# A change to a kernel

A Trainium2 kernel in Tile. Each change is traced through the code before it is run; then its result is given, and at the end why.

## The kernel

This version passes the check below. Parts that the changes do not touch are left out, as marked.

~~~python
import math
from collections import deque
from contextlib import ExitStack
import concourse.bass as bass
import concourse.tile as tile
from concourse import mybir
from concourse.masks import make_identity
from concourse._compat import with_exitstack
F32 = mybir.dt.float32
BF16 = mybir.dt.bfloat16
I32 = mybir.dt.int32
AF = mybir.ActivationFunctionType
ALU = mybir.AluOpType
AX = mybir.AxisListType
PSUM = bass.MemoryType.PSUM
P = 128
D = 128
TPG = 4
GT = TPG * P
LN_EPS = 1e-5
FP4_BLOCK = 16
TIE_DOWN = 1.0 - 2.0**-22
ROUND_HALF = 1.5 * 2.0**22
EXP_BITS = 0x7F800000
MASKED = -1e30
class Steps:
    def __init__(self):
        self.todo = deque()
        self.n = 0
    def add(self, gen):
        self.todo.append(gen)
    def step(self):
        while self.todo:
            try:
                next(self.todo[0])
                return True
            except StopIteration:
                self.todo.popleft()
        return False
    def drain(self):
        while self.step():
            pass
@with_exitstack
def adaln_two_layers(ctx: ExitStack, tc: tile.TileContext, ins, out: bass.AP):
    nc = tc.nc
    X = ins["L0_attn_X"].flatten_outer_dims()
    NTOK = X.shape[0]
    NG = NTOK // GT
    NB = ins["L0_c"].shape[0]
    HID0 = ins["L0_ffn_w_gate"].shape[0]
    HCH = [(c, min(P, HID0 - c)) for c in range(0, HID0, P)]
    NBLK0 = HID0 // FP4_BLOCK
    NEXP = ins["L1_ffn_gate_w"].shape[0]
    ACTIVE = NEXP - 4
    HID1 = ins["L1_ffn_w1"].shape[2]
    NCH = ACTIVE * HID1 // P
    HEADS, G, C = 16, 16, 8
    HPT = P // HEADS
    NPOS = HEADS * G
    SCALE0 = 1.0 / math.sqrt(D)
    SCALE1 = 1.0 / math.sqrt(2.0 * D)
    const = ctx.enter_context(tc.tile_pool(name="const", bufs=1))
    xpool = ctx.enter_context(tc.tile_pool(name="xres", bufs=1))
    ln = ctx.enter_context(tc.tile_pool(name="ln", bufs=3))
    def const_load(name, src, shape):
        t = const.tile(shape, F32, tag=name, name=name)
        nc.sync.dma_start(t, src)
        return t
    mod_in = ctx.enter_context(ExitStack())
    mp = mod_in.enter_context(tc.tile_pool(name="mod", bufs=1))
    mps = mod_in.enter_context(tc.tile_pool(name="modps", bufs=2, space=PSUM))
    def mod_load(name, src, shape):
        t = mp.tile(shape, F32, tag=name, name=name)
        nc.sync.dma_start(t, src)
        return t
    c_sb = [mod_load(f"c{l}", ins[f"L{l}_c"], [NB, D]) for l in range(2)]
    wmod_sb = [mod_load(f"wmod{l}", ins[f"L{l}_wmod"], [D, 6 * D]) for l in range(2)]
    xg = []
    for g in range(NG):
        xg.append(xpool.tile([P, TPG, D], F32, tag=f"x{g}", name=f"x{g}"))
    def load_x(g):
        nc.sync.dma_start(xg[g], X[g * GT : (g + 1) * GT, :].rearrange("(i p) d -> p i d", p=P))
    load_x(0)
# ... lines 84 to 92 left out
    for which in ("gate", "up"):
        t = const.tile([P, len(HCH), D], F32, tag=f"wraw{which}", name=f"wraw{which}")
        for ci, (c0, cn) in enumerate(HCH):
            nc.sync.dma_start(t[:cn, ci, :], ins[f"L0_ffn_w_{which}"][c0 : c0 + cn, :])
        ffn_raw[which] = t
    ffn_raw["down"] = const_load("wrawdown", ins["L0_ffn_w_down"], [D, HID0])
    wqkv = const_load("wqkv", ins["L1_attn_qkv_kernel"], [D, 3 * D])
    bqkv = const_load("bqkv", ins["L1_attn_qkv_bias"][0].partition_broadcast(P), [P, 3 * D])
    ident = const.tile([P, P], F32, tag="ident", name="ident")
    make_identity(nc, ident)
    mhalf = const.tile([P, TPG], F32, tag="mhalf", name="mhalf")
    nc.gpsimd.memset(mhalf, -0.5)
    modT = []
    for l in range(2):
        sc = mp.tile([NB, D], F32, tag=f"sc{l}", name=f"sc{l}")
        nc.scalar.activation(sc, c_sb[l], AF.Silu)
        pt = mps.tile([P, 512], F32, tag="mps", name=f"mps_t{l}")
        nc.tensor.transpose(pt[:, :NB], sc, ident[:NB, :NB])
        scT = mp.tile([D, NB], F32, tag=f"scT{l}", name=f"scT{l}")
        nc.vector.tensor_copy(scT, pt[:, :NB])
        pm = mps.tile([P, 512], F32, tag="mps", name=f"mps_m{l}")
# ... lines 114 to 121 left out
        m = const.tile([D, 6, NB], F32, tag=f"mod{l}", name=f"mod{l}")
# ... lines 123 to 125 left out
        for k in (2, 5):
            mag = mp.tile([D, NB], F32, tag=f"mag{l}{k}", name=f"mag{l}{k}")
            nc.scalar.activation(mag, m[:, k, :], AF.Abs)
            nc.vector.tensor_scalar_max(mag, mag, 0.25)
            sgn = mp.tile([D, NB], F32, tag=f"sgn{l}{k}", name=f"sgn{l}{k}")
# ... lines 131 to 134 left out
    def layernorm(g, tag):
        x = xg[g]
        st = ln.tile([P, TPG, 6], F32, tag="st", name=f"st{tag}{g}")
        mv = ln.tile([P, TPG, 2], F32, tag="mv", name=f"mv{tag}{g}")
        for i in range(TPG):
            nc.vector.bn_stats(st[:, i, :], x[:, i, :])
            nc.vector.bn_aggr(mv[:, i, :], st[:, i, :])
        rstd = ln.tile([P, TPG], F32, tag="rstd", name=f"rstd{tag}{g}")
        nc.vector.tensor_scalar_add(rstd, mv[:, :, 1], LN_EPS)
        nc.gpsimd.tensor_tensor(rstd, rstd, mhalf, ALU.pow)
        xn = ln.tile([P, TPG, D], F32, tag="xn", name=f"xn{tag}{g}")
        for i in range(TPG):
            nc.vector.tensor_scalar(
                xn[:, i, :], x[:, i, :], mv[:, i, 0:1], rstd[:, i : i + 1], ALU.subtract, ALU.mult
            )
        return xn
    def transposed(ps, src):
        for i in range(TPG):
            nc.tensor.transpose(ps[:, i * P : (i + 1) * P], src(i), ident)
    def modulated(dst, ps, mod, k, g):
        for h in range(2):
            b = 2 * g + h
            nc.scalar.activation(
                dst[:, h * 256 : (h + 1) * 256],
                ps[:, h * 256 : (h + 1) * 256],
                AF.Identity,
                bias=mod[:, k, b : b + 1],
                scale=mod[:, k + 1, b : b + 1],
            )
    def gated(dst, src, mod, k, g):
        for h in range(2):
            b = 2 * g + h
            nc.scalar.activation(
                dst[:, h * 256 : (h + 1) * 256],
                src[:, h * 256 : (h + 1) * 256],
                AF.Copy,
                scale=mod[:, k, b : b + 1],
            )
    def spread(ps, col):
        nc.tensor.transpose(ps, col.to_broadcast([D, P]), ident)
    def run(preps, mains):
        for _ in preps(0):
            pass
        for g in range(len(xg)):
            ahead = Steps()
            if g + 1 < len(xg):
                ahead.add(preps(g + 1))
            for _ in mains(g):
                ahead.step()
            ahead.drain()
    with ExitStack() as ph:
        sb2 = ph.enter_context(tc.tile_pool(name="a_sb2", bufs=2))
        sb4 = ph.enter_context(tc.tile_pool(name="a_sb4", bufs=4))
        ps = ph.enter_context(tc.tile_pool(name="a_ps", bufs=4, space=PSUM))
        ps_s = ph.enter_context(tc.tile_pool(name="a_ps_s", bufs=2, space=PSUM))
        ps_t = ph.enter_context(tc.tile_pool(name="a_ps_t", bufs=2, space=PSUM))
        made = {}
        def a_prep(g):
            xn = layernorm(g, "a")
            yield
            pt = ps.tile([P, 512], F32, tag="ps", name=f"a_xt{g}")
            transposed(pt, lambda i: xn[:, i, :])
            hT = sb2.tile([D, GT], F32, tag="hT", name=f"a_hT{g}")
            modulated(hT, pt, modT[0], 0, g)
            yield
            pq = ps.tile([P, 512], F32, tag="ps", name=f"a_pq{g}")
            nc.tensor.matmul(pq, lhsT=wq, rhs=hT, start=True, stop=True)
            qT = sb2.tile([D, GT], F32, tag="qT", name=f"a_qT{g}")
            nc.vector.tensor_scalar_add(qT, pq, bq)
            pk = ps.tile([P, 512], F32, tag="ps", name=f"a_pk{g}")
            nc.tensor.matmul(pk, lhsT=wk, rhs=hT, start=True, stop=True)
            kT = sb2.tile([D, GT], F32, tag="kT", name=f"a_kT{g}")
            nc.scalar.activation(kT, pk, AF.Identity, bias=bk)
            yield
            pv = ps.tile([P, TPG, D], F32, tag="ps", name=f"a_pv{g}")
            for i in range(TPG):
                nc.tensor.matmul(pv[:, i, :], lhsT=hT[:, i * P : (i + 1) * P], rhs=wv, start=True, stop=True)
            v = sb2.tile([P, TPG, D], F32, tag="v", name=f"a_v{g}")
            nc.vector.tensor_tensor(v, pv, bv.unsqueeze(1).to_broadcast([P, TPG, D]), ALU.add)
            made[g] = qT, kT, v
        def a_main(g):
            qT, kT, v = made.pop(g)
            probs = []
            for h in range(2):
                s = ps_s.tile([P, 2, 256], F32, tag="s", name=f"a_s{g}_{h}")
# ... lines 220 to 227 left out
                nm = sb4.tile([P, 2], F32, tag="nm", name=f"a_nm{g}_{h}")
                nc.vector.tensor_reduce(nm, s, AX.X, ALU.max, negate=True)
                nc.vector.tensor_scalar_mul(nm, nm, SCALE0)
                p = sb4.tile([P, 2, 256], F32, tag="p", name=f"a_p{g}_{h}")
                sm = sb4.tile([P, 2], F32, tag="sm", name=f"a_sm{g}_{h}")
# ... lines 233 to 237 left out
                rs = sb4.tile([P, 2], F32, tag="rs", name=f"a_rs{g}_{h}")
# ... lines 239 to 243 left out
            av = ps.tile([P, 512], F32, tag="ps", name=f"a_av{g}")
            for h in range(2):
                pt = ps_t.tile([P, 2, 256], F32, tag="pt", name=f"a_pt{g}_{h}")
# ... lines 247 to 251 left out
                pT = sb4.tile([P, 2, 256], F32, tag="pT", name=f"a_pT{g}_{h}")
# ... lines 253 to 262 left out
            oT = sb2.tile([D, GT], F32, tag="oT", name=f"a_oT{g}")
            gated(oT, av, modT[0], 2, g)
            yield
            po = ps.tile([P, 512], F32, tag="ps", name=f"a_po{g}")
# ... lines 267 to 270 left out
    with ExitStack() as ph:
        wsb = ph.enter_context(tc.tile_pool(name="b_w", bufs=1))
        sb2 = ph.enter_context(tc.tile_pool(name="b_sb2", bufs=2))
        sb3 = ph.enter_context(tc.tile_pool(name="b_sb3", bufs=3))
        ps = ph.enter_context(tc.tile_pool(name="b_ps", bufs=4, space=PSUM))
        ps_g = ph.enter_context(tc.tile_pool(name="b_ps_g", bufs=2, space=PSUM))
        ps_u = ph.enter_context(tc.tile_pool(name="b_ps_u", bufs=2, space=PSUM))
        def fp4(pool, dst, src, n, p, tag, name):
            F = FP4_BLOCK
            sc = pool.tile([p, n], F32, tag=f"sc{tag}", name=f"sc{name}")
            nc.vector.tensor_reduce(sc, src, AX.X, ALU.max, apply_absolute_value=True)
            nc.vector.tensor_scalar(sc, sc, 1.0 / 6.0, 1e-12, ALU.mult, ALU.max)
            r = pool.tile([p, n], F32, tag=f"r{tag}", name=f"r{name}")
            nc.vector.reciprocal(r, sc)
            xn = pool.tile([p, n, F], F32, tag=f"xn{tag}", name=f"qx{name}")
# ... lines 286 to 288 left out
            k = pool.tile([p, n, F], F32, tag=f"k{tag}", name=f"qk{name}")
# ... lines 290 to 295 left out
        for which in ("gate", "up"):
            t = wsb.tile([D, HID0], F32, tag=f"w{which}T", name=f"w{which}T")
            pw = ps.tile([P, 512], F32, tag="ps", name=f"b_pw{which}")
            for ci, (c0, cn) in enumerate(HCH):
                wq4 = wsb.tile([P, D], F32, tag=f"wz{which}{ci}", name=f"wz{which}{ci}")
# ... lines 301 to 305 left out
        wq4 = wsb.tile([P, HID0], F32, tag="wzdown", name="wzdown")
        blocks = lambda a: a.rearrange("p (n f) -> p n f", f=FP4_BLOCK)
        fp4(sb2, blocks(wq4), blocks(ffn_raw["down"]), NBLK0, P, "wd", "wdown")
        wdT = wsb.tile([P, len(HCH), D], F32, tag="wdT", name="wdT")
        for ci, (c0, cn) in enumerate(HCH):
            pw = ps.tile([P, 512], F32, tag="ps", name=f"b_pwd{ci}")
            nc.tensor.transpose(pw[:cn, :D], wq4[:, c0 : c0 + cn], ident)
            nc.scalar.copy(wdT[:cn, ci, :], pw[:cn, :D])
        made, quantised = {}, {}
        def b_prep(g):
            xn = layernorm(g, "b")
            yield
            bc = ps.tile([P, 2, 2, D], F32, tag="ps", name=f"b_bc{g}")
# ... lines 319 to 321 left out
            hm = sb2.tile([P, TPG, D], F32, tag="hm", name=f"b_hm{g}")
# ... lines 323 to 331 left out
            hq = sb2.tile([P, TPG, D], F32, tag="hq", name=f"b_hq{g}")
# ... lines 333 to 335 left out
            pt = ps.tile([P, 512], F32, tag="ps", name=f"b_xt{g}")
            transposed(pt, lambda i: hq[:, i, :])
            hT = sb2.tile([D, GT], F32, tag="hT", name=f"b_hT{g}")
            nc.scalar.copy(hT, pt)
            made[g] = hT
        def b_main(g):
            hT = made.pop(g)
            hh = sb2.tile([P, TPG, HID0], F32, tag="hh", name=f"b_hh{g}")
            for i in range(TPG):
                tok = slice(i * P, (i + 1) * P)
                pg = ps_g.tile([P, 512], F32, tag="g", name=f"b_pg{g}_{i}")
                nc.tensor.matmul(pg[:, :HID0], lhsT=hT[:, tok], rhs=wT["gate"], start=True, stop=True)
                pu = ps_u.tile([P, 512], F32, tag="u", name=f"b_pu{g}_{i}")
                nc.tensor.matmul(pu[:, :HID0], lhsT=hT[:, tok], rhs=wT["up"], start=True, stop=True)
                sl = sb3.tile([P, HID0], F32, tag="sl", name=f"b_sl{g}_{i}")
# ... lines 351 to 353 left out
            hq2 = sb2.tile([P, TPG, HID0], F32, tag="hq2", name=f"b_hq2{g}")
# ... lines 355 to 362 left out
        def b_down(g):
            hq2 = quantised.pop(g)
            hq2T = sb2.tile([P, len(HCH), GT], F32, tag="hq2T", name=f"b_hq2T{g}")
            py = ps.tile([P, 512], F32, tag="ps", name=f"b_py{g}")
            for ci, (c0, cn) in enumerate(HCH):
                pt = ps.tile([P, 512], F32, tag="ps", name=f"b_pt{g}_{ci}")
# ... lines 369 to 375 left out
            oT = sb2.tile([D, GT], F32, tag="oT", name=f"b_oT{g}")
            gated(oT, py, modT[0], 5, g)
            po = ps.tile([P, 512], F32, tag="ps", name=f"b_po{g}")
# ... lines 379 to 383 left out
    dw = ctx.enter_context(tc.tile_pool(name="d_w", bufs=1))
    with ExitStack() as ph:
        one = ph.enter_context(tc.tile_pool(name="c_one", bufs=1))
        sb2 = ph.enter_context(tc.tile_pool(name="c_sb2", bufs=2))
        sb3 = ph.enter_context(tc.tile_pool(name="c_sb3", bufs=3))
        sb4 = ph.enter_context(tc.tile_pool(name="c_sb4", bufs=4))
        ps = ph.enter_context(tc.tile_pool(name="c_ps", bufs=1, space=PSUM))
        ps_s = ph.enter_context(tc.tile_pool(name="c_ps_s", bufs=3, space=PSUM))
        ps_o = ph.enter_context(tc.tile_pool(name="c_ps_o", bufs=1, space=PSUM))
        w1 = dw.tile([D, ACTIVE, HID1], F32, tag="w1", name="w1")
        nc.sync.dma_start(w1, ins["L1_ffn_w1"][:ACTIVE].rearrange("e d h -> d e h"))
        w3 = dw.tile([D, ACTIVE, HID1], F32, tag="w3", name="w3")
        nc.sync.dma_start(w3, ins["L1_ffn_w3"][:ACTIVE].rearrange("e d h -> d e h"))
        w2 = dw.tile([P, NCH, D], F32, tag="w2", name="w2")
        nc.sync.dma_start(
            w2, ins["L1_ffn_w2"][:ACTIVE].flatten_outer_dims().rearrange("(c p) d -> p c d", p=P)
        )
        wr = dw.tile([NEXP, D], F32, tag="wr", name="wr")
        nc.sync.dma_start(wr, ins["L1_ffn_gate_w"])
        L = 32
        R = 8
        NBK = TPG * 4
        NU = TPG * 2
        assert L == 2 * 2 * R and P == G * R == 4 * L
        identb = one.tile([P, P], BF16, tag="identb", name="identb")
        nc.vector.tensor_copy(identb, ident)
        pos = one.tile([P, G, R], F32, tag="pos", name="pos")
        nc.gpsimd.iota(
            pos, pattern=[[1, G], [G, R]], base=0, channel_multiplier=0, allow_small_or_imprecise_dtypes=True
        )
        posf = pos.rearrange("p g r -> p (g r)")
        pw = ps.tile([P, 512], F32, tag="ps", name="c_pos")
        nc.tensor.transpose(pw[:, :P], posf, ident)
        posp = one.tile([P, 1], F32, tag="posp", name="posp")
        nc.vector.tensor_copy(posp, pw[:, 0:1])
        mask_q = one.tile([P, 2, P], BF16, tag="mask_q", name="mask_q")
        mask_k = one.tile([P, 2, P], BF16, tag="mask_k", name="mask_k")
# ... lines 421 to 423 left out
        VS = C + 1
        toks = []
        for i in range(2):
            t = one.tile([P, G, 2, L], F32, tag=f"tok{i}", name=f"tok{i}")
# ... lines 428 to 431 left out
        made, outs = {}, {}
        def c_prep(g):
            xn = layernorm(g, "c")
            yield
            pt = ps.tile([P, 512], F32, tag="ps", name=f"c_xt{g}")
            transposed(pt, lambda i: xn[:, i, :])
            hT = sb2.tile([D, GT], F32, tag="hT", name=f"c_hT{g}")
            modulated(hT, pt, modT[1], 0, g)
            yield
            qkT = sb3.tile([P, 2, NBK, P], F32, tag="qkT", name=f"c_qkT{g}")
            qT, kT = qkT[:, 0, :, :], qkT[:, 1, :, :]
            v = sb3.tile([P, NBK, 4, L], F32, tag="v", name=f"c_v{g}")
            made[g] = qT, kT, v
            for i in range(TPG):
                pq = ps.tile([P, 512], F32, tag="ps", name=f"c_pq{g}_{i}")
                nc.tensor.matmul(
                    pq[:, : 3 * D], lhsT=hT[:, i * P : (i + 1) * P], rhs=wqkv, start=True, stop=True
                )
                split = lambda a: a.rearrange("p (g t c) -> p g t c", g=G, t=3)
                tok = toks[i % 2]
                src, bias = split(pq[:, : 3 * D]), split(bqkv)
                nc.vector.tensor_tensor(tok[:, :, 0, 0:C], src[:, :, 0, :], bias[:, :, 0, :], ALU.add)
                nc.vector.tensor_tensor(
                    tok[:, :, 1, 0 : 2 * VS].rearrange("p g (t c) -> p g t c", t=2)[:, :, :, 0:C],
                    src[:, :, 1:3, :], bias[:, :, 1:3, :], ALU.add,
                )
                for t in range(2):
                    nc.vector.transpose(
                        qkT[:, t, 4 * i : 4 * (i + 1), :].rearrange("p h (g r) -> p g h r", g=G),
                        tok[:, :, t, :],
                    )
                yield
                pt = ps.tile([P, 4, P], F32, tag="ps", name=f"c_pv{g}_{i}")
                for j in range(4):
                    nc.tensor.transpose(pt[:, j, :], kT[:, 4 * i + j, :], ident)
                nc.scalar.copy(v[:, 4 * i : 4 * (i + 1), :, :].rearrange("p j l c -> p j (l c)"), pt)
                yield
        def maxima(u):
            g, n = u
            qT, kT, _ = made[g]
            if n == 0:
                outs["mx", g] = sb2.tile([P, NU, 4, 3], F32, tag="mx", name=f"c_mx{g}")
            mx = outs["mx", g]
            s = [ps_s.tile([P, 2, 512], F32, tag="s", name=f"c_s{g}_{n}_{j}") for j in range(2)]
# ... lines 476 to 500 left out
        def spread_maxima(g):
            mx = outs.pop(("mx", g))
            qT = made[g][0]
            m = sb2.tile([P, 4, NU, 2], F32, tag="m", name=f"c_m{g}")
# ... lines 505 to 507 left out
            pt = ps.tile([P, 512], F32, tag="ps", name=f"c_pm{g}")
            nc.tensor.transpose(pt[: 4 * NBK, :P], m.rearrange("p l n b -> p (l n b)"), ident)
            mT = sb2.tile([4 * NBK, P], F32, tag="mT", name=f"c_mT{g}")
# ... lines 511 to 513 left out
        def probs(u):
            g, n = u
            qT, kT, _ = made[g]
            s = [ps_s.tile([P, 2, 512], F32, tag="s", name=f"c_t{g}_{n}_{j}") for j in range(2)]
# ... lines 518 to 537 left out
            for j in range(2):
                t = sb4.tile([P, 2, 384], F32, tag="p", name=f"c_p{g}_{n}_{j}")
# ... lines 540 to 542 left out
        def values(u, p):
# ... lines 544 to 547 left out
            if e == 0:
                outs["po"] = ps_o.tile([P, 512], F32, tag="po", name=f"c_po{g}_{i}")
# ... lines 550 to 563 left out
            if e == 1:
                if i == 0:
                    outs["o", g] = sb2.tile([P, TPG, G, L], F32, tag="o", name=f"c_o{g}")
# ... lines 567 to 570 left out
        def c_post(g):
            made.pop(g)
            o = outs.pop(("o", g))
            rs = sb2.tile([P, TPG, G], F32, tag="rs", name=f"c_rs{g}")
            nc.vector.reciprocal(rs, o[:, :, :, VS + C])
            a = sb2.tile([P, TPG, D], F32, tag="a", name=f"c_a{g}")
# ... lines 577 to 585 left out
            bc = ps.tile([P, 2, D], F32, tag="ps", name=f"c_bc{g}")
            for h in range(2):
                spread(bc[:, h, :], modT[1][:, 2, 2 * g + h : 2 * g + h + 1])
            per_batch = a.rearrange("p (b i) d -> p b i d", b=2)
            nc.vector.tensor_tensor(
                per_batch, per_batch, bc.unsqueeze(2).to_broadcast([P, 2, TPG // 2, D]), ALU.mult
            )
            nc.gpsimd.tensor_tensor(xg[g], xg[g], a, ALU.add)
        for _ in c_prep(0):
            pass
        LAG = NU + 2
        beside = Steps()
        units = [(g, n) for g in range(NG) for n in range(NU)]
        before = None
        for n in range(len(units) + LAG + 1):
            if n < len(units):
                if n % NU == 0:
                    beside.drain()
# ... lines 604 to 619 left out
    with ExitStack() as ph:
        one = ph.enter_context(tc.tile_pool(name="d_one", bufs=1))
        sb2 = ph.enter_context(tc.tile_pool(name="d_sb2", bufs=2))
        sb4 = ph.enter_context(tc.tile_pool(name="d_sb4", bufs=4))
        ps = ph.enter_context(tc.tile_pool(name="d_ps", bufs=2, space=PSUM))
        ps_g = ph.enter_context(tc.tile_pool(name="d_ps_g", bufs=2, space=PSUM))
        ps_u = ph.enter_context(tc.tile_pool(name="d_ps_u", bufs=2, space=PSUM))
        ps_y = ph.enter_context(tc.tile_pool(name="d_ps_y", bufs=2, space=PSUM))
        E = ACTIVE
        pw = ps.tile([P, 512], F32, tag="ps", name="d_pwr")
        nc.tensor.transpose(pw[:, :NEXP], wr, ident[:NEXP, :NEXP])
        wrT = one.tile([D, NEXP], F32, tag="wrT", name="wrT")
        nc.vector.tensor_copy(wrT, pw[:, :NEXP])
        later = one.tile([P, TPG, E], F32, tag="later", name="later")
        for e in range(E):
            nc.gpsimd.memset(later[:, :, e : e + 1], float(E - 1 - e))
        w1f = w1.rearrange("p e h -> p (e h)")
        w3f = w3.rearrange("p e h -> p (e h)")
        parts = []
        for c in range(NCH):
            lo, hi, here = c * P, (c + 1) * P, []
            while lo < hi:
                e = lo // HID1
                end = min(hi, (e + 1) * HID1)
                here.append((e, lo - c * P, end - c * P, lo == e * HID1, end == (e + 1) * HID1))
                lo = end
            parts.append(here)
        made = {}
        def d_prep(g):
            xn = layernorm(g, "d")
            yield
            pt = ps.tile([P, 512], F32, tag="ps", name=f"d_xt{g}")
            transposed(pt, lambda i: xn[:, i, :])
            hT = sb2.tile([D, GT], F32, tag="hT", name=f"d_hT{g}")
            modulated(hT, pt, modT[1], 3, g)
            yield
            pl = ps.tile([P, TPG, E], F32, tag="ps", name=f"d_pl{g}")
            for i in range(TPG):
                nc.tensor.matmul(
                    pl[:, i, :], lhsT=hT[:, i * P : (i + 1) * P], rhs=wrT[:, :E], start=True, stop=True
                )
            small = lambda n, w: sb2.tile([P, TPG, w], F32, tag=n, name=f"d_{n}{g}")
            per_token = lambda a: a.to_broadcast([P, TPG, E])
            mx, pr, z = small("mx", 1), small("pr", E), small("z", 1)
            nc.vector.tensor_reduce(mx, pl, AX.X, ALU.max)
            nc.vector.tensor_tensor(pr, pl, per_token(mx), ALU.subtract)
            nc.scalar.activation(pr, pr, AF.Exp)
            nc.vector.tensor_reduce(z, pr, AX.X, ALU.add)
            nc.vector.reciprocal(z, z)
            nc.vector.tensor_tensor(pr, pr, per_token(z), ALU.mult)
            yield
            rank = small("rank", E)
            nc.vector.tensor_copy(rank, later)
            for d in range(1, E):
                ge = small(f"ge{d}", E - d)
                nc.vector.tensor_tensor(ge, pr[:, :, : E - d], pr[:, :, d:], ALU.is_ge)
                nc.vector.tensor_tensor(rank[:, :, : E - d], rank[:, :, : E - d], ge, ALU.subtract)
                nc.vector.tensor_tensor(rank[:, :, d:], rank[:, :, d:], ge, ALU.add)
            cw = small("cw", E)
            nc.vector.scalar_tensor_tensor(cw, rank, 1.5, pr, ALU.is_lt, ALU.mult)
            tot = small("tot", 1)
            nc.vector.tensor_reduce(tot, cw, AX.X, ALU.add)
            nc.vector.reciprocal(tot, tot)
            nc.vector.tensor_tensor(cw, cw, per_token(tot), ALU.mult)
            yield
            cwb = sb2.tile([P, E, GT], F32, tag="cwb", name=f"d_cwb{g}")
            for e in range(E):
                pc = ps.tile([P, 512], F32, tag="ps", name=f"d_pc{g}_{e}")
                for i in range(TPG):
                    spread(pc[:, i * P : (i + 1) * P], cw[:, i, e : e + 1])
                nc.scalar.copy(cwb[:, e, :], pc)
                yield
            made[g] = hT, cwb
        def d_main(g):
            hT, cwb = made.pop(g)
            acc = sb2.tile([D, GT], F32, tag="acc", name=f"d_acc{g}")
            y = {}
            def down(c, h):
                for e, r0, r1, first, last in parts[c]:
                    if first:
                        y[e] = ps_y.tile([P, 512], F32, tag="y", name=f"d_y{g}_{e}")
                    nc.tensor.matmul(y[e], lhsT=w2[r0:r1, c, :], rhs=h[r0:r1, :], start=first, stop=last)
                    if last and e == 0:
                        nc.vector.tensor_tensor(acc, y[e], cwb[:, e, :], ALU.mult)
                    elif last:
                        t = sb2.tile([D, GT], F32, tag="wy", name=f"d_wy{g}_{e}")
                        nc.vector.tensor_tensor(t, y[e], cwb[:, e, :], ALU.mult)
                        nc.gpsimd.tensor_tensor(acc, acc, t, ALU.add)
            before = None
            for c in range(NCH):
                pg = ps_g.tile([P, 512], F32, tag="g", name=f"d_pg{g}_{c}")
                nc.tensor.matmul(pg, lhsT=w1f[:, c * P : (c + 1) * P], rhs=hT, start=True, stop=True)
                pu = ps_u.tile([P, 512], F32, tag="u", name=f"d_pu{g}_{c}")
                nc.tensor.matmul(pu, lhsT=w3f[:, c * P : (c + 1) * P], rhs=hT, start=True, stop=True)
                sl = sb4.tile([P, GT], F32, tag="sl", name=f"d_sl{g}_{c}")
                nc.scalar.activation(sl, pg, AF.Silu)
                h = sb4.tile([P, GT], F32, tag="h", name=f"d_h{g}_{c}")
                nc.vector.tensor_tensor(h, sl, pu, ALU.mult)
                if before is not None:
                    down(*before)
                before = c, h
                yield
            down(*before)
            gated(acc, acc, modT[1], 5, g)
            po = ps.tile([P, 512], F32, tag="ps", name=f"d_po{g}")
            transposed(po, lambda i: acc[:, i * P : (i + 1) * P])
            o = sb2.tile([P, TPG, D], F32, tag="o", name=f"d_o{g}")
            nc.vector.tensor_tensor(
                o.rearrange("p i d -> p (i d)"), xg[g].rearrange("p i d -> p (i d)"), po, ALU.add
            )
            nc.sync.dma_start(out[g * GT : (g + 1) * GT, :].rearrange("(i p) d -> p i d", p=P), o)
        run(d_prep, d_main)
_INS = [
    "L0_attn_X", "L0_attn_W_q", "L0_attn_W_k", "L0_attn_W_v", "L0_attn_b_q", "L0_attn_b_k", "L0_attn_b_v",
    "L0_ffn_w_gate", "L0_ffn_w_up", "L0_ffn_w_down", "L0_c", "L0_wmod",
    "L1_attn_qkv_kernel", "L1_attn_qkv_bias", "L1_ffn_gate_w", "L1_ffn_w1", "L1_ffn_w2", "L1_ffn_w3",
    "L1_c", "L1_wmod",
]
def kernel(**inputs):
# ... lines 739 to 745 left out
    for name in _INS:
        a = _np.ascontiguousarray(inputs[name])
        arrays[f"in_{name}_dram"] = a
        args[name] = nc.dram_tensor(
# ... lines 750 to 752 left out
    out = nc.dram_tensor("out_0_dram", shape, _mybir.dt.float32, kind="ExternalOutput").ap()
# ... lines 754 to 758 left out
~~~

## The check

Each version is built for the chip and then run in the instruction-level simulator with its race detector on. The run must end, and the outputs must be finite and agree with the reference within bounds. A version can fail by a data race, a semaphore race, a deadlock, NaN or inf, wrong values, a read of memory that it has not written, or a refusal by the build. The simulator fills memory that was never written with NaN and refuses most reads of bytes that still belong to an earlier tile. Tile gives a tile its slot at its first write; tiles of one tag take their slots in the order in which the code first writes them, while other ready work may be reordered; a deadlock over slots is found when the kernel is built.

## Change 1, to the kernel above

~~~diff
--- before.py
+++ after.py
@@ -9,6 +9,7 @@
 F32 = mybir.dt.float32
 BF16 = mybir.dt.bfloat16
 I32 = mybir.dt.int32
+U32 = mybir.dt.uint32
 AF = mybir.ActivationFunctionType
 ALU = mybir.AluOpType
 AX = mybir.AxisListType
@@ -53,7 +54,15 @@
     NEXP = ins["L1_ffn_gate_w"].shape[0]
     ACTIVE = NEXP - 4
     HID1 = ins["L1_ffn_w1"].shape[2]
-    NCH = ACTIVE * HID1 // P
+    NCH = 2 * HID1 // P
+    PAIRS = [(a, b) for a in range(ACTIVE) for b in range(a + 1, ACTIVE)]
+    NP = len(PAIRS)
+    ST = 256
+    NTILE = (NTOK + NP * (ST - 1)) // ST
+    SPARE = NTILE - NTOK // ST
+    ROWS = NP * NTOK + SPARE * ST
+    TOKEN, WEIGHT, RES, GATE, ROW = D, D + 1, D + 4, 2 * D + 4, 3 * D + 4
+    NONE = 1 << 20
     HEADS, G, C = 16, 16, 8
     HPT = P // HEADS
     NPOS = HEADS * G
@@ -62,6 +71,7 @@
     const = ctx.enter_context(tc.tile_pool(name="const", bufs=1))
     xpool = ctx.enter_context(tc.tile_pool(name="xres", bufs=1))
     ln = ctx.enter_context(tc.tile_pool(name="ln", bufs=3))
+    dram = ctx.enter_context(tc.tile_pool(name="dram", bufs=1, space=bass.MemoryType.DRAM))
     def const_load(name, src, shape):
         t = const.tile(shape, F32, tag=name, name=name)
         nc.sync.dma_start(t, src)
@@ -98,6 +108,15 @@
     ffn_raw["down"] = const_load("wrawdown", ins["L0_ffn_w_down"], [D, HID0])
     wqkv = const_load("wqkv", ins["L1_attn_qkv_kernel"], [D, 3 * D])
     bqkv = const_load("bqkv", ins["L1_attn_qkv_bias"][0].partition_broadcast(P), [P, 3 * D])
+    slots = dram.tile([ROWS, ROW], F32, name="slots")
+    empty = const.tile([P, RES], F32, tag="empty", name="empty")
+    nc.gpsimd.memset(empty, 0.0)
+    nc.gpsimd.memset(empty[:, TOKEN : TOKEN + 1].bitcast(I32), NONE)
+    per = ROWS // P
+    assert ROWS % P == 0
+    nc.sync.dma_start(
+        slots.rearrange("(p n) c -> p n c", p=P)[:, :, 0:RES], empty.unsqueeze(1).to_broadcast([P, per, RES])
+    )
     ident = const.tile([P, P], F32, tag="ident", name="ident")
     make_identity(nc, ident)
     mhalf = const.tile([P, TPG], F32, tag="mhalf", name="mhalf")
@@ -390,16 +409,29 @@
         ps = ph.enter_context(tc.tile_pool(name="c_ps", bufs=1, space=PSUM))
         ps_s = ph.enter_context(tc.tile_pool(name="c_ps_s", bufs=3, space=PSUM))
         ps_o = ph.enter_context(tc.tile_pool(name="c_ps_o", bufs=1, space=PSUM))
-        w1 = dw.tile([D, ACTIVE, HID1], F32, tag="w1", name="w1")
-        nc.sync.dma_start(w1, ins["L1_ffn_w1"][:ACTIVE].rearrange("e d h -> d e h"))
-        w3 = dw.tile([D, ACTIVE, HID1], F32, tag="w3", name="w3")
-        nc.sync.dma_start(w3, ins["L1_ffn_w3"][:ACTIVE].rearrange("e d h -> d e h"))
-        w2 = dw.tile([P, NCH, D], F32, tag="w2", name="w2")
-        nc.sync.dma_start(
-            w2, ins["L1_ffn_w2"][:ACTIVE].flatten_outer_dims().rearrange("(c p) d -> p c d", p=P)
-        )
         wr = dw.tile([NEXP, D], F32, tag="wr", name="wr")
         nc.sync.dma_start(wr, ins["L1_ffn_gate_w"])
+        pw = ps.tile([P, 512], F32, tag="ps", name="d_pwr")
+        nc.tensor.transpose(pw[:, :NEXP], wr, ident[:NEXP, :NEXP])
+        wrT = one.tile([D, NEXP], F32, tag="wrT", name="wrT")
+        nc.vector.tensor_copy(wrT, pw[:, :NEXP])
+        E = ACTIVE
+        later = one.tile([P, TPG, E], F32, tag="later", name="later")
+        for e in range(E):
+            nc.gpsimd.memset(later[:, :, e : e + 1], float(E - 1 - e))
+        nxt = dw.tile([P, NP], F32, tag="nxt", name="nxt")
+        for n in range(NP):
+            nc.gpsimd.memset(nxt[:, n : n + 1], float(n * NTOK))
+        before_f = one.tile([P, P], F32, tag="before_f", name="before_f")
+        nc.gpsimd.memset(before_f, 1.0)
+        nc.gpsimd.affine_select(
+            out=before_f, in_=before_f, compare_op=ALU.is_gt, fill=0.0, base=0,
+            pattern=[[1, P]], channel_multiplier=-1,
+        )
+        before_b = one.tile([P, P], BF16, tag="before_b", name="before_b")
+        nc.vector.tensor_copy(before_b, before_f)
+        ones_b = one.tile([P, P], BF16, tag="ones_b", name="ones_b")
+        nc.gpsimd.memset(ones_b, 1.0)
         L = 32
         R = 8
         NBK = TPG * 4
@@ -591,6 +623,110 @@
                 per_batch, per_batch, bc.unsqueeze(2).to_broadcast([P, 2, TPG // 2, D]), ALU.mult
             )
             nc.gpsimd.tensor_tensor(xg[g], xg[g], a, ALU.add)
+            yield
+            yield from route(g)
+        def route(g):
+            xn = layernorm(g, "d")
+            rows = sb2.tile([P, TPG, ROW], F32, tag="rows", name=f"d_rows{g}")
+            nc.gpsimd.iota(
+                rows[:, :, TOKEN : TOKEN + 1].bitcast(I32), pattern=[[P, TPG], [0, 1]], base=g * GT,
+                channel_multiplier=1,
+            )
+            nc.gpsimd.tensor_copy(rows[:, :, RES : RES + D], xg[g])
+            yield
+            bc = ps.tile([P, 2, 2, D], F32, tag="ps", name=f"d_bc{g}")
+            for h in range(2):
+                for k in range(2):
+                    spread(bc[:, h, k, :], modT[1][:, 4 - k, 2 * g + h : 2 * g + h + 1])
+            hm = rows[:, :, 0:D]
+            per_batch = lambda a: a.rearrange("p (b i) d -> p b i d", b=2)
+            for k, op in ((0, ALU.mult), (1, ALU.add)):
+                nc.vector.tensor_tensor(
+                    per_batch(hm),
+                    per_batch(xn if k == 0 else hm),
+                    bc[:, :, k, :].unsqueeze(2).to_broadcast([P, 2, TPG // 2, D]),
+                    op,
+                )
+            yield
+            bc = ps.tile([P, 2, D], F32, tag="ps", name=f"d_gb{g}")
+            for h in range(2):
+                spread(bc[:, h, :], modT[1][:, 5, 2 * g + h : 2 * g + h + 1])
+            nc.scalar.copy(
+                per_batch(rows[:, :, GATE : GATE + D]), bc.unsqueeze(2).to_broadcast([P, 2, TPG // 2, D])
+            )
+            yield
+            pt = ps.tile([P, 512], F32, tag="ps", name=f"d_xt{g}")
+            transposed(pt, lambda i: rows[:, i, 0:D])
+            hT = sb2.tile([D, GT], F32, tag="hT", name=f"d_hT{g}")
+            nc.scalar.copy(hT, pt)
+            yield
+            pl = ps.tile([P, TPG, E], F32, tag="ps", name=f"d_pl{g}")
+            for i in range(TPG):
+                nc.tensor.matmul(
+                    pl[:, i, :], lhsT=hT[:, i * P : (i + 1) * P], rhs=wrT[:, :E], start=True, stop=True
+                )
+            small = lambda n, w, t=F32: sb2.tile([P, TPG, w], t, tag=n, name=f"d_{n}{g}")
+            per_token = lambda a: a.to_broadcast([P, TPG, E])
+            mx, pr, z = small("mxr", 1), small("pr", E), small("z", 1)
+            nc.vector.tensor_reduce(mx, pl, AX.X, ALU.max)
+            nc.vector.tensor_tensor(pr, pl, per_token(mx), ALU.subtract)
+            nc.scalar.activation(pr, pr, AF.Exp)
+            yield
+            nc.vector.tensor_reduce(z, pr, AX.X, ALU.add)
+            nc.vector.reciprocal(z, z)
+            nc.vector.tensor_tensor(pr, pr, per_token(z), ALU.mult)
+            rank = small("rank", E)
+            nc.vector.tensor_copy(rank, later)
+            for d in range(1, E):
+                ge = small(f"ge{d}", E - d)
+                nc.vector.tensor_tensor(ge, pr[:, :, : E - d], pr[:, :, d:], ALU.is_ge)
+                nc.vector.tensor_tensor(rank[:, :, : E - d], rank[:, :, : E - d], ge, ALU.subtract)
+                nc.vector.tensor_tensor(rank[:, :, d:], rank[:, :, d:], ge, ALU.add)
+            sel = small("sel", E)
+            nc.vector.tensor_scalar(sel, rank, 1.5, None, ALU.is_lt)
+            cw = small("cw", E)
+            nc.vector.tensor_tensor(cw, sel, pr, ALU.mult)
+            tot = small("tot", 1)
+            nc.vector.tensor_reduce(tot, cw, AX.X, ALU.add)
+            nc.vector.reciprocal(tot, tot)
+            nc.vector.tensor_tensor(cw, cw, per_token(tot), ALU.mult)
+            yield
+            pair, wa, wb = small("pair", NP), small("wa", NP), small("wb", NP)
+            n = 0
+            for e in range(E - 1):
+                m = E - 1 - e
+                to = slice(n, n + m)
+                first = lambda a: a[:, :, e : e + 1].to_broadcast([P, TPG, m])
+                nc.vector.tensor_tensor(pair[:, :, to], sel[:, :, e + 1 :], first(sel), ALU.mult)
+                nc.vector.tensor_tensor(wa[:, :, to], pair[:, :, to], first(cw), ALU.mult)
+                nc.vector.tensor_tensor(wb[:, :, to], pair[:, :, to], cw[:, :, e + 1 :], ALU.mult)
+                n += m
+            for k, w in enumerate((wa, wb)):
+                nc.vector.tensor_reduce(rows[:, :, WEIGHT + k : WEIGHT + k + 1], w, AX.X, ALU.add)
+            pairb = small("pairb", NP, BF16)
+            nc.vector.tensor_copy(pairb, pair)
+            sums = sb2.tile([P, TPG + 1, NP], BF16, tag="sums", name=f"d_sums{g}")
+            nc.vector.memset(sums[:, 0, :], 0.0)
+            for i in range(TPG):
+                nc.vector.tensor_tensor(sums[:, i + 1, :], sums[:, i, :], pairb[:, i, :], ALU.add)
+            pn = ps.tile([P, TPG + 1, NP], F32, tag="ps", name=f"d_pn{g}")
+            flat = lambda a: a.rearrange("p i n -> p (i n)")
+            nc.tensor.matmul(flat(pn), lhsT=ones_b, rhs=flat(sums), start=True, stop=False)
+            nc.tensor.matmul(flat(pn[:, :TPG, :]), lhsT=before_b, rhs=flat(pairb), start=False, stop=True)
+            at = sb2.tile([P, TPG + 1, NP], F32, tag="at", name=f"d_at{g}")
+            nc.vector.tensor_tensor(at, pn, nxt.unsqueeze(1).to_broadcast([P, TPG + 1, NP]), ALU.add)
+            nc.vector.tensor_copy(nxt, at[:, TPG, :])
+            nc.vector.tensor_tensor(wa, at[:, :TPG, :], pair, ALU.mult)
+            where = small("where", 1)
+            nc.vector.tensor_reduce(where, wa, AX.X, ALU.add)
+            index = small("index", 1, U32)
+            nc.vector.tensor_copy(index, where)
+            yield
+            for i in range(TPG):
+                nc.gpsimd.indirect_dma_start(
+                    slots[:, :], bass.IndirectOffsetOnAxis(ap=index[:, i, :], axis=0), rows[:, i, :], None
+                )
+                yield
         for _ in c_prep(0):
             pass
         LAG = NU + 2
@@ -624,17 +760,49 @@
         ps = ph.enter_context(tc.tile_pool(name="d_ps", bufs=2, space=PSUM))
         ps_g = ph.enter_context(tc.tile_pool(name="d_ps_g", bufs=2, space=PSUM))
         ps_u = ph.enter_context(tc.tile_pool(name="d_ps_u", bufs=2, space=PSUM))
-        ps_y = ph.enter_context(tc.tile_pool(name="d_ps_y", bufs=2, space=PSUM))
-        E = ACTIVE
-        pw = ps.tile([P, 512], F32, tag="ps", name="d_pwr")
-        nc.tensor.transpose(pw[:, :NEXP], wr, ident[:NEXP, :NEXP])
-        wrT = one.tile([D, NEXP], F32, tag="wrT", name="wrT")
-        nc.vector.tensor_copy(wrT, pw[:, :NEXP])
-        later = one.tile([P, TPG, E], F32, tag="later", name="later")
-        for e in range(E):
-            nc.gpsimd.memset(later[:, :, e : e + 1], float(E - 1 - e))
-        w1f = w1.rearrange("p e h -> p (e h)")
-        w3f = w3.rearrange("p e h -> p (e h)")
+        ps_y = ph.enter_context(tc.tile_pool(name="d_ps_y", bufs=1, space=PSUM))
+        steps = {}
+        for k, of in ((0, 0), (1, 1)):
+            steps[k] = [PAIRS[n][of] - PAIRS[n - 1][of] for n in range(1, NP)]
+        coef = one.tile([1, 3, NP - 1], F32, tag="coef", name="coef")
+        for k in range(2):
+            for n in range(NP - 1):
+                nc.gpsimd.memset(coef[:, 1 + k, n : n + 1], float(steps[k][n]))
+        number = one.tile([1, NTILE], F32, tag="number", name="number")
+        nc.gpsimd.iota(
+            number, pattern=[[1, NTILE]], base=0, channel_multiplier=0, allow_small_or_imprecise_dtypes=True
+        )
+        base = one.tile([1, NP], F32, tag="base", name="base")
+        for n in range(NP):
+            nc.gpsimd.memset(base[:, n : n + 1], float(n * NTOK - (ST - 1)))
+        full = one.tile([1, NP], F32, tag="full", name="full")
+        nc.vector.tensor_tensor(full, nxt[0:1, :], base, ALU.subtract)
+        fulli = one.tile([1, NP], I32, tag="fulli", name="fulli")
+        nc.vector.tensor_copy(fulli, full)
+        nc.vector.tensor_scalar(fulli, fulli, ST.bit_length() - 1, None, ALU.arith_shift_right)
+        nc.vector.tensor_copy(full, fulli)
+        begin = one.tile([1, NP - 1], F32, tag="begin", name="begin")
+        nc.vector.tensor_copy(begin[:, 0:1], full[:, 0:1])
+        for n in range(1, NP - 1):
+            nc.vector.tensor_tensor(begin[:, n : n + 1], begin[:, n - 1 : n], full[:, n : n + 1], ALU.add)
+        nc.vector.tensor_scalar(coef[:, 0, :], full[:, : NP - 1], float(-ST), float(NTOK), ALU.mult, ALU.add)
+        past = one.tile([1, NTILE, NP - 1], F32, tag="past", name="past")
+        nc.vector.tensor_tensor(
+            past, number.unsqueeze(2).to_broadcast([1, NTILE, NP - 1]),
+            begin.unsqueeze(1).to_broadcast([1, NTILE, NP - 1]), ALU.is_ge,
+        )
+        told = one.tile([1, NTILE, 3], F32, tag="told", name="told")
+        for k in range(3):
+            part = one.tile([1, NTILE, NP - 1], F32, tag=f"part{k}", name=f"part{k}")
+            nc.vector.tensor_tensor(
+                part, past, coef[:, k, :].unsqueeze(1).to_broadcast([1, NTILE, NP - 1]), ALU.mult
+            )
+            nc.vector.tensor_reduce(told[:, :, k : k + 1], part, AX.X, ALU.add)
+        nc.vector.tensor_scalar(number, number, float(ST), None, ALU.mult)
+        nc.vector.tensor_tensor(told[:, :, 0], told[:, :, 0], number, ALU.add)
+        nc.vector.tensor_scalar(told[:, :, 2], told[:, :, 2], 1.0, None, ALU.add)
+        toldi = one.tile([1, NTILE, 3], I32, tag="toldi", name="toldi")
+        nc.vector.tensor_copy(toldi, told)
         parts = []
         for c in range(NCH):
             lo, hi, here = c * P, (c + 1) * P, []
@@ -644,91 +812,101 @@
                 here.append((e, lo - c * P, end - c * P, lo == e * HID1, end == (e + 1) * HID1))
                 lo = end
             parts.append(here)
-        made = {}
-        def d_prep(g):
-            xn = layernorm(g, "d")
-            yield
-            pt = ps.tile([P, 512], F32, tag="ps", name=f"d_xt{g}")
-            transposed(pt, lambda i: xn[:, i, :])
-            hT = sb2.tile([D, GT], F32, tag="hT", name=f"d_hT{g}")
-            modulated(hT, pt, modT[1], 3, g)
-            yield
-            pl = ps.tile([P, TPG, E], F32, tag="ps", name=f"d_pl{g}")
-            for i in range(TPG):
-                nc.tensor.matmul(
-                    pl[:, i, :], lhsT=hT[:, i * P : (i + 1) * P], rhs=wrT[:, :E], start=True, stop=True
-                )
-            small = lambda n, w: sb2.tile([P, TPG, w], F32, tag=n, name=f"d_{n}{g}")
-            per_token = lambda a: a.to_broadcast([P, TPG, E])
-            mx, pr, z = small("mx", 1), small("pr", E), small("z", 1)
-            nc.vector.tensor_reduce(mx, pl, AX.X, ALU.max)
-            nc.vector.tensor_tensor(pr, pl, per_token(mx), ALU.subtract)
-            nc.scalar.activation(pr, pr, AF.Exp)
-            nc.vector.tensor_reduce(z, pr, AX.X, ALU.add)
-            nc.vector.reciprocal(z, z)
-            nc.vector.tensor_tensor(pr, pr, per_token(z), ALU.mult)
-            yield
-            rank = small("rank", E)
-            nc.vector.tensor_copy(rank, later)
-            for d in range(1, E):
-                ge = small(f"ge{d}", E - d)
-                nc.vector.tensor_tensor(ge, pr[:, :, : E - d], pr[:, :, d:], ALU.is_ge)
-                nc.vector.tensor_tensor(rank[:, :, : E - d], rank[:, :, : E - d], ge, ALU.subtract)
-                nc.vector.tensor_tensor(rank[:, :, d:], rank[:, :, d:], ge, ALU.add)
-            cw = small("cw", E)
-            nc.vector.scalar_tensor_tensor(cw, rank, 1.5, pr, ALU.is_lt, ALU.mult)
-            tot = small("tot", 1)
-            nc.vector.tensor_reduce(tot, cw, AX.X, ALU.add)
-            nc.vector.reciprocal(tot, tot)
-            nc.vector.tensor_tensor(cw, cw, per_token(tot), ALU.mult)
-            yield
-            cwb = sb2.tile([P, E, GT], F32, tag="cwb", name=f"d_cwb{g}")
-            for e in range(E):
-                pc = ps.tile([P, 512], F32, tag="ps", name=f"d_pc{g}_{e}")
-                for i in range(TPG):
-                    spread(pc[:, i * P : (i + 1) * P], cw[:, i, e : e + 1])
-                nc.scalar.copy(cwb[:, e, :], pc)
-                yield
-            made[g] = hT, cwb
-        def d_main(g):
-            hT, cwb = made.pop(g)
-            acc = sb2.tile([D, GT], F32, tag="acc", name=f"d_acc{g}")
-            y = {}
-            def down(c, h):
-                for e, r0, r1, first, last in parts[c]:
-                    if first:
-                        y[e] = ps_y.tile([P, 512], F32, tag="y", name=f"d_y{g}_{e}")
-                    nc.tensor.matmul(y[e], lhsT=w2[r0:r1, c, :], rhs=h[r0:r1, :], start=first, stop=last)
-                    if last and e == 0:
-                        nc.vector.tensor_tensor(acc, y[e], cwb[:, e, :], ALU.mult)
-                    elif last:
-                        t = sb2.tile([D, GT], F32, tag="wy", name=f"d_wy{g}_{e}")
-                        nc.vector.tensor_tensor(t, y[e], cwb[:, e, :], ALU.mult)
-                        nc.gpsimd.tensor_tensor(acc, acc, t, ALU.add)
+        w1d, w3d, w2d = ins["L1_ffn_w1"], ins["L1_ffn_w3"], ins["L1_ffn_w2"].flatten_outer_dims()
+        SP = mybir.EngineType.SP
+        never = "made on the chip from counts of tokens, within these bounds for any counts"
+        def value(n, k, most):
+            return nc.values_load(
+                toldi[0:1, n, k : k + 1], engines=[SP], min_val=0, max_val=most,
+                skip_runtime_bounds_check_because=never,
+            )
+        made, outs = {}, {}
+        def load(n):
+            r = value(n, 0, ROWS - ST)
+            sl = sb2.tile([P, ST // P, ROW], F32, tag="slot", name=f"d_slot{n}")
+            nc.sync.dma_start(sl, slots[bass.ds(r, ST), :].rearrange("(b p) c -> p b c", p=P))
+            wg = sb2.tile([D, 2 * HID1], F32, tag="wg", name=f"d_wg{n}")
+            wu = sb2.tile([D, 2 * HID1], F32, tag="wu", name=f"d_wu{n}")
+            wd = sb2.tile([P, NCH, D], F32, tag="wd", name=f"d_wd{n}")
+            ex = [value(n, 1 + k, ACTIVE - 1) for k in range(2)]
+            for dst, src in ((wg, w1d), (wu, w3d)):
+                for k in range(2):
+                    nc.sync.dma_start(
+                        dst[:, k * HID1 : (k + 1) * HID1],
+                        src[bass.ds(ex[k], 1), :, :].rearrange("e d h -> (e d) h"),
+                    )
+            for k in range(2):
+                lo, end = k * HID1, (k + 1) * HID1
+                while lo < end:
+                    r0 = lo % P
+                    hi = min(end, lo + P - r0) if r0 or end - lo < P else lo + (end - lo) // P * P
+                    of = w2d[bass.ds(ex[k] * HID1 + (lo - k * HID1), hi - lo), :]
+                    if hi - lo > P:
+                        nc.sync.dma_start(wd[:, lo // P : hi // P, :], of.rearrange("(c p) d -> p c d", p=P))
+                    else:
+                        nc.sync.dma_start(wd[r0 : r0 + hi - lo, lo // P, :], of)
+                    lo = hi
+            made[n] = sl, wg, wu, wd
+        def turn(n):
+            sl = made[n][0]
+            pt = ps.tile([P, ST], F32, tag="ps", name=f"d_st{n}")
+            for b in range(ST // P):
+                nc.tensor.transpose(pt[:, b * P : (b + 1) * P], sl[:, b, 0:D], ident)
+            hT = sb2.tile([D, ST], F32, tag="sT", name=f"d_sT{n}")
+            nc.vector.tensor_copy(hT, pt)
+            outs[n] = hT
+        def tile_of(n):
+            sl, wg, wu, wd = made.pop(n)
+            hT = outs.pop(n)
+            y = [ps_y.tile([P, ST // P, D], F32, tag=f"y{k}", name=f"d_y{n}_{k}") for k in range(2)]
+            def down(cs, h):
+                for j, c in enumerate(cs):
+                    for k, r0, r1, first, last in parts[c]:
+                        for b in range(ST // P):
+                            nc.tensor.matmul(
+                                y[k][:, b, :], lhsT=h[r0:r1, j, b * P : (b + 1) * P], rhs=wd[r0:r1, c, :],
+                                start=first and b == 0, stop=last,
+                            )
             before = None
-            for c in range(NCH):
-                pg = ps_g.tile([P, 512], F32, tag="g", name=f"d_pg{g}_{c}")
-                nc.tensor.matmul(pg, lhsT=w1f[:, c * P : (c + 1) * P], rhs=hT, start=True, stop=True)
-                pu = ps_u.tile([P, 512], F32, tag="u", name=f"d_pu{g}_{c}")
-                nc.tensor.matmul(pu, lhsT=w3f[:, c * P : (c + 1) * P], rhs=hT, start=True, stop=True)
-                sl = sb4.tile([P, GT], F32, tag="sl", name=f"d_sl{g}_{c}")
-                nc.scalar.activation(sl, pg, AF.Silu)
-                h = sb4.tile([P, GT], F32, tag="h", name=f"d_h{g}_{c}")
-                nc.vector.tensor_tensor(h, sl, pu, ALU.mult)
+            for c0 in range(0, NCH, 2):
+                cs = range(c0, min(c0 + 2, NCH))
+                m = len(cs)
+                pg = ps_g.tile([P, 2, ST], F32, tag="g", name=f"d_pg{n}_{c0}")
+                pu = ps_u.tile([P, 2, ST], F32, tag="u", name=f"d_pu{n}_{c0}")
+                for to, w in ((pg, wg), (pu, wu)):
+                    for j, c in enumerate(cs):
+                        nc.tensor.matmul(
+                            to[:, j, :], lhsT=w[:, c * P : (c + 1) * P], rhs=hT, start=True, stop=True
+                        )
+                act = sb4.tile([P, 2, ST], F32, tag="act", name=f"d_act{n}_{c0}")
+                nc.scalar.activation(act[:, :m, :], pg[:, :m, :], AF.Silu)
+                h = sb4.tile([P, 2, ST], F32, tag="h", name=f"d_h{n}_{c0}")
+                nc.vector.tensor_tensor(h[:, :m, :], act[:, :m, :], pu[:, :m, :], ALU.mult)
                 if before is not None:
                     down(*before)
-                before = c, h
-                yield
+                elif n + 1 < NTILE:
+                    turn(n + 1)
+                before = cs, h
             down(*before)
-            gated(acc, acc, modT[1], 5, g)
-            po = ps.tile([P, 512], F32, tag="ps", name=f"d_po{g}")
-            transposed(po, lambda i: acc[:, i * P : (i + 1) * P])
-            o = sb2.tile([P, TPG, D], F32, tag="o", name=f"d_o{g}")
-            nc.vector.tensor_tensor(
-                o.rearrange("p i d -> p (i d)"), xg[g].rearrange("p i d -> p (i d)"), po, ALU.add
-            )
-            nc.sync.dma_start(out[g * GT : (g + 1) * GT, :].rearrange("(i p) d -> p i d", p=P), o)
-        run(d_prep, d_main)
+            if n + 2 < NTILE:
+                load(n + 2)
+            o = sb2.tile([P, ST // P, D], F32, tag="o", name=f"d_o{n}")
+            for b in range(ST // P):
+                weight = lambda k: sl[:, b, WEIGHT + k : WEIGHT + k + 1]
+                nc.vector.tensor_scalar(o[:, b, :], y[0][:, b, :], weight(0), None, ALU.mult)
+                nc.vector.scalar_tensor_tensor(o[:, b, :], y[1][:, b, :], weight(1), o[:, b, :], ALU.mult, ALU.add)
+            nc.gpsimd.tensor_tensor(o, o, sl[:, :, GATE : GATE + D], ALU.mult)
+            nc.gpsimd.tensor_tensor(o, o, sl[:, :, RES : RES + D], ALU.add)
+            for b in range(ST // P):
+                nc.gpsimd.indirect_dma_start(
+                    out, bass.IndirectOffsetOnAxis(ap=sl[:, b, TOKEN : TOKEN + 1].bitcast(U32), axis=0),
+                    o[:, b, :], None, bounds_check=NTOK - 1, oob_is_err=False,
+                )
+        load(0)
+        load(1)
+        turn(0)
+        for n in range(NTILE):
+            tile_of(n)
 _INS = [
     "L0_attn_X", "L0_attn_W_q", "L0_attn_W_k", "L0_attn_W_v", "L0_attn_b_q", "L0_attn_b_k", "L0_attn_b_v",
     "L0_ffn_w_gate", "L0_ffn_w_up", "L0_ffn_w_down", "L0_c", "L0_wmod",
~~~

### Trace

1. The hunks in order.
- `U32` added.
- `NCH` becomes `2 * HID1 // P`; new constants `PAIRS`, `NP`, `ST`=256, `NTILE`, `SPARE`, `ROWS`, and row layout TOKEN=128, WEIGHT=129, RES=132, GATE=260, ROW=388.
- A DRAM pool `dram`.
- `slots` [ROWS, 388] in DRAM; `empty` [128, 132]; one DMA fills columns `0:RES` of every row.
- Phase c: `w1`, `w3`, `w2` removed; `wrT`, `later`, `nxt` (pool `dw`), `before_f`, `before_b`, `ones_b` added; PSUM tag `ps` of `c_ps` (bufs=1).
- `c_post` becomes a generator and runs `route(g)`: `rows`, router, pair counts in `pn`, indirect scatter into `slots`.
- Phase d: `ps_y` bufs 1 with tags `y0`, `y1`; the tile table `toldi`.
- `load`, `turn`, `tile_of` replace `d_prep` and `d_main`; tags `slot`, `wg`, `wu`, `wd` in `d_sb2` (bufs=2); indirect scatter into `out`.

2. Is `route` ever run? `c_post` had no `yield` in its printed lines. Now a plain call only creates a generator. The call site lies in lines 604 to 619, which are left out, as are lines 577 to 585. Nothing is concluded from them; the trace assumes the generator is driven.

3. Who writes `slots` before `load` reads it? The fill writes `slots.rearrange(...)[:, :, 0:RES]`, columns 0 to 131 of all rows. The scatter writes all 388 columns, but only for rows named in `index`, NTOK rows in total. `load` reads `slots[bass.ds(r, ST), :]`, all 388 columns of 256 rows.
The tiles cover NTILE·256 rows. NTILE = (NTOK + NP·255)//256 exceeds NTOK/256 whenever NP ≥ 2: for ACTIVE=4, NP=6 and NTILE = NTOK/256 + 5. So more rows are read than were scattered, for any routing. The padding rows have columns 132 to 387 never written. The load either counts as a read of unwritten DRAM or brings NaN into `sl`.

4. Where does that NaN go? For a padding row, columns 0:128 are 0, so `hT` is 0, `y` is 0 and the weights are 0. If NaN did come into `sl`, `nc.gpsimd.tensor_tensor(o, o, sl[:, :, GATE : GATE + D], ALU.mult)` would give 0·NaN = NaN in `o`. The token field is `NONE` = 2^20, above `bounds_check=NTOK - 1`, with `oob_is_err=False`, so the row is dropped from `out`. Such a NaN would appear on the way, not in the output. This is a run-time fault in phase d.

5. Is `rows` whole before the scatter reads it? The writers are `0:D` (hm), 128 (iota), 129 and 130 (`tensor_reduce` for k=0,1), `RES : RES + D` = 132:260 and `GATE : GATE + D` = 260:388. Column 131 has no writer. The scatter reads `rows[:, i, :]`, column 131 included. For g=0 and g=1 the two slots may hold fresh bytes or bytes of tiles from earlier phases; from g=2 on, column 131 lies in a slot reused from an earlier `rows` tile. This is a read of bytes the tile never wrote, met at run time in phase c, before step 3's fault.

6. `c_ps` has one slot and `route` takes it five times: `d_bc`, `d_gb`, `d_xt`, `d_pl`, `d_pn`. Each tile's readers are traced before the next `yield`; `pl` is last read by the subtract ahead of the `yield`. No tile of tag `ps` is held across a yield, so interleaving with `c_prep` adds no cycle here.

7. The `pn` group: the first matmul has `start=True` and writes all (TPG+1)·NP columns; the second has `start=False` on the first TPG·NP columns of the same bank, where the bits are set, and adds. Counts in `sums` are at most 4, exact in bf16. `nxt` is written by memsets in phase c before its first read, and `dw` outlives the phase.

8. The `y` groups: `start=first and b == 0`. The b=0 matmul clears the bits of the whole bank on all quadrants; b=1's first matmul finds clear bits and overwrites. The Trainium skill, "PSUM — Partial Sum Buffer", gives this as a working idiom when the groups use disjoint columns, and `y[k][:, 0, :]` and `y[k][:, 1, :]` do. Banks in phase d: ps 2, g 2, u 2, y0 1, y1 1, total 8.

9. Slots of tag `slot` (bufs=2), by hand.
- `load(0)` writes `d_slot0` into slot A; `load(1)` writes `d_slot1` into slot B.
- `tile_of(0)` traces `turn(1)` among the matmuls, then `load(2)`, whose DMA is the first write of `d_slot2`. It needs a slot, and slot A frees only after the last reader of `d_slot0`.
- Those readers are traced after `load(2)`: `weight(k)` on VectorE, the two GpSimd `tensor_tensor` ops and the indirect DMA reading the token column.
Does a cycle close? The DMA of `d_slot2` waits for those readers. The readers need `y` (matmuls of tile 0, traced earlier), `sl` of tile 0 and the tile `o`, of another tag. None needs anything of `load(2)`, and none runs on the sync queue. `d_slot2` is the next first write of its tag, and other ready work may be reordered around it. The DMA stalls until the scatter of tile 0 has finished, then proceeds. For `wg`, `wu`, `wd` the readers of tile 0 all precede `load(2)`. A middle trip repeats this with A and B swapped; the last two trips skip the load through `n + 2 < NTILE`. No deadlock follows from the printed lines.

10. The table. `full` = (count + 255) >> 8 per pair; `begin` is its running sum. `told[0]` = 256·n + Σ past·(NTOK − 256·full), which for pair p is p·NTOK + 256·(n − begin). Surplus tiles fall to the last pair; the highest start is at most (NP−1)·NTOK + 256·(NTILE−1) = ROWS − 256. In bounds. A pair's tiles stay inside its NTOK rows, so no token is processed twice. The expert ids follow `steps`, with +1 for the second.

11. Legality. The fill has a broadcast source in a middle dim and 128 partitions outermost. Descriptors per engine are 8·per = ROWS/16, below 65,535 while ROWS is under 2^20. GpSimd compute operands are all in SBUF. `wd` pieces use the same partition splits as `parts`, which the matmuls read. The shift on `fulli` is int32 in and out. About 3·NTILE `values_load` registers on SP are taken; the Trainium skill does not say where that limit bites. HID1 and NTOK are not printed, so the SBUF total cannot be formed; `rows` adds 2·6208 bytes while `w1`, `w3`, `w2` leave.

12. Weighing. No refusal or deadlock follows from the printed lines, though register use and the unseen call of `c_post` remain open. These two faults hold on every schedule. The first met is step 5: the scatter reads column 131 of `rows`, never written by that tile, in slots that held earlier tiles. Step 3, unwritten columns of padding rows in `slots`, comes later and would show as an unwritten read or as NaN. The forecast is a refused read of unwritten or foreign bytes.

Verdict before the run: it reads memory that it has not written, or goes out of bounds (chance of passing: 12 in 100).

### Result

The version read memory that it had not written, or went out of bounds.

~~~text
RuntimeError: Attempt to read data for sbuf tensor d_rows0_5020 (id: 847) accessed memory that's potentially conflicting with
  - b_hh14_3643 (line 362, id: 727)
~~~

## Why change 1 failed

Another version passed the same check. Against the failing version (the hunks that bear on the fault; 3 others are left out):

~~~diff
--- before.py
+++ after.py
@@ -59,9 +59,8 @@
     NP = len(PAIRS)
     ST = 256
     NTILE = (NTOK + NP * (ST - 1)) // ST
-    SPARE = NTILE - NTOK // ST
-    ROWS = NP * NTOK + SPARE * ST
-    TOKEN, WEIGHT, RES, GATE, ROW = D, D + 1, D + 4, 2 * D + 4, 3 * D + 4
+    ROWS = NP * NTOK
+    TOKEN, WEIGHT, RES, GATE, ROW = D, D + 1, D + 3, 2 * D + 3, 3 * D + 3
     NONE = 1 << 20
     HEADS, G, C = 16, 16, 8
     HPT = P // HEADS
@@ -109,14 +108,14 @@
     wqkv = const_load("wqkv", ins["L1_attn_qkv_kernel"], [D, 3 * D])
     bqkv = const_load("bqkv", ins["L1_attn_qkv_bias"][0].partition_broadcast(P), [P, 3 * D])
     slots = dram.tile([ROWS, ROW], F32, name="slots")
-    empty = const.tile([P, RES], F32, tag="empty", name="empty")
+    empty = mp.tile([P, ROW], F32, tag="empty", name="empty")
     nc.gpsimd.memset(empty, 0.0)
     nc.gpsimd.memset(empty[:, TOKEN : TOKEN + 1].bitcast(I32), NONE)
-    per = ROWS // P
-    assert ROWS % P == 0
-    nc.sync.dma_start(
-        slots.rearrange("(p n) c -> p n c", p=P)[:, :, 0:RES], empty.unsqueeze(1).to_broadcast([P, per, RES])
-    )
+    for n in range(NP):
+        nc.sync.dma_start(
+            slots[n * NTOK : n * NTOK + ST, :].rearrange("(p n) c -> p n c", p=P),
+            empty.unsqueeze(1).to_broadcast([P, ST // P, ROW]),
+        )
     ident = const.tile([P, P], F32, tag="ident", name="ident")
     make_identity(nc, ident)
     mhalf = const.tile([P, TPG], F32, tag="mhalf", name="mhalf")
@@ -786,13 +787,17 @@
         for n in range(1, NP - 1):
             nc.vector.tensor_tensor(begin[:, n : n + 1], begin[:, n - 1 : n], full[:, n : n + 1], ALU.add)
         nc.vector.tensor_scalar(coef[:, 0, :], full[:, : NP - 1], float(-ST), float(NTOK), ALU.mult, ALU.add)
+        last = one.tile([1, NP], F32, tag="last", name="last")
+        nc.vector.tensor_scalar(last, nxt[0:1, :], float(-ST), None, ALU.add)
+        nc.vector.tensor_tensor(last, last, start, ALU.max)
+        nc.vector.tensor_tensor(coef[:, 3, :], last[:, 1:], last[:, : NP - 1], ALU.subtract)
         past = one.tile([1, NTILE, NP - 1], F32, tag="past", name="past")
         nc.vector.tensor_tensor(
             past, number.unsqueeze(2).to_broadcast([1, NTILE, NP - 1]),
             begin.unsqueeze(1).to_broadcast([1, NTILE, NP - 1]), ALU.is_ge,
         )
-        told = one.tile([1, NTILE, 3], F32, tag="told", name="told")
-        for k in range(3):
+        told = one.tile([1, NTILE, 4], F32, tag="told", name="told")
+        for k in range(4):
             part = one.tile([1, NTILE, NP - 1], F32, tag=f"part{k}", name=f"part{k}")
             nc.vector.tensor_tensor(
                 part, past, coef[:, k, :].unsqueeze(1).to_broadcast([1, NTILE, NP - 1]), ALU.mult
@@ -800,8 +805,10 @@
             nc.vector.tensor_reduce(told[:, :, k : k + 1], part, AX.X, ALU.add)
         nc.vector.tensor_scalar(number, number, float(ST), None, ALU.mult)
         nc.vector.tensor_tensor(told[:, :, 0], told[:, :, 0], number, ALU.add)
+        nc.vector.tensor_scalar(told[:, :, 3], told[:, :, 3], last[:, 0:1], None, ALU.add)
+        nc.vector.tensor_tensor(told[:, :, 0], told[:, :, 0], told[:, :, 3], ALU.min)
         nc.vector.tensor_scalar(told[:, :, 2], told[:, :, 2], 1.0, None, ALU.add)
-        toldi = one.tile([1, NTILE, 3], I32, tag="toldi", name="toldi")
+        toldi = one.tile([1, NTILE, 4], I32, tag="toldi", name="toldi")
         nc.vector.tensor_copy(toldi, told)
         parts = []
         for c in range(NCH):
~~~

The change sets `TOKEN, WEIGHT, RES, GATE, ROW = D, D + 1, D + 4, 2 * D + 4, 3 * D + 4`. In `route`, the writers of `rows` cover columns 0 to 127 (`hm`), 128 (iota), 129 and 130 (the two `tensor_reduce` weights), 132 to 259 and 260 to 387. Column 131 has no writer.

The message names no instruction, but by the code only the scatter of `rows[:, i, :]` reads that column. `d_rows0` took SBUF that `b_hh14` of phase b had used, so those bytes still belonged to it. The deciding rule is the simulator's, shown in the message: such a read is refused.

The repair sets `RES` to `D + 3` and `ROW` to `3 * D + 3`. The fields then fill all 387 columns, which cures the fault.

Only the checker objects: column 131 travels to `slots` and `sl`, and no computing instruction reads it.

The trace's second fault, unwritten columns in padding rows of `slots`, was not reached (not run). The passing version does not have it. It fills whole rows for the first `ST` rows of each pair and clamps each tile's start with `ALU.min` to `last`, so loads cover only filled or scattered rows.

The trace in hindsight. The forecast was right. Step 5 decided it: "Column 131 has no writer". The message settles its open point for g=0: the slot held bytes of `b_hh14`.

At least two statements are false. Step 1 says that `c_post` "becomes a generator". No hunk touches the call site in lines 604 to 619, and `route` ran from there, so `c_post` was already driven as a generator, with a `yield` in its left-out lines. Step 10 says "A pair's tiles stay inside its NTOK rows". The last pair's surplus tiles can start as high as ROWS − 256, in the `SPARE` rows past NP·NTOK; neither affected the verdict.

Step 2 rested on left-out lines; the read of `d_rows0` shows that `route` runs. The build went through, which settles the slot question of step 9 and the register doubt of step 11. Steps 3 and 4 remain not run, and the ACTIVE=4 of step 3 was an example.

To carry over. When a change packs several fields into one row tile and a DMA moves the whole row, list the writer of every column against the offset constants; a padding column without a writer is a read of unwritten bytes or of an earlier tile's bytes.
